# A change to a kernel

A Trainium2 kernel in raw Bass. Each change is traced through the code before it is run; then its result is given, and at the end why.

## The kernel

This version passes the check below. Parts that the changes do not touch are left out, as marked.

~~~python
from contextlib import ExitStack
# ... lines 2 to 7 stand in the diff
AX = mybir.AxisListType.X
P = 128
STEPS = 3
def capsule_routing(nc, r_seq, table, s_w, s_b, out):
    BATCH, SEQ = r_seq.shape
    ITEMS, D = table.shape
    K = s_w.shape[1] // D
    assert D == P and BATCH % P == 0 and s_b.shape[0] == K * D
    CHUNKS = BATCH // P
    SLOTS = 64
    HALVES = P // SLOTS
    TILES = P // HALVES
    PAIRS = TILES * HALVES
    COLS = PAIRS * K
    BLOCK = 8
    BLOCKS = TILES // BLOCK
    FILL = 4
# ... lines 25 to 27 left out
    GROUP = FILL * P
    GROUPS = -(-ITEMS // GROUP)
    STAGES = 8
# ... lines 31 to 81 stand in the diff
        slot_weight = sb("slot_weight", [P, HALVES, SLOTS])
        overflow = sb("overflow", [P, CHUNKS])
        overflow_any = sb("overflow_any", [P, 1])
        flag = sb("flag", [1, 1], I32)
# ... lines 86 to 91 stand in the diff
        newestT = sb("newestT", [P, P])
# ... lines 93 to 102 stand in the diff
        shifted = factor
        peak = sb("peak", [P, PAIRS])
        total = sb("total", [P, PAIRS])
        ratio = sb("ratio", [P, PAIRS])
# ... lines 107 to 120 stand in the diff
        bias_rep_ready = sem("bias_rep_ready")
        ones_ready = sem("ones_ready")
# ... lines 123 to 125 left out
        setup_out = sem("setup_out")
        slots_ready = sem("slots_ready")
        slotsT_ready = sem("slotsT_ready")
        index_ready = sem("index_ready")
# ... lines 130 to 136 stand in the diff
        caps_ps_ready = sem("caps_ps_ready")
        squares_ready = sem("squares_ready")
# ... lines 139 to 143 left out
        proj_ready = sem("proj_ready")
        logits_ready = sem("logits_ready")
        shifted_ready = sem("shifted_ready")
        expd_ready = sem("expd_ready")
        coef_ready = sem("coef_ready")
        match_in_ready = sem("match_in_ready")
        match_ready = sem("match_ready")
        match_shifted = sem("match_shifted")
        match_expd = sem("match_expd")
# ... lines 153 to 169 stand in the diff
        g_coef = coef[:, 0:HALF * K].rearrange("p (i k) -> p i k", k=K)
        g_exp = expd[:, 0:HALF * K].rearrange("p (i k) -> p i k", k=K)
        g_exponent = shifted[:, 0:HALF * K].rearrange("p (i k) -> p i k", k=K)
# ... lines 173 to 197 left out
        g_match_shifted = sem("g_match_shifted")
        g_match_expd = sem("g_match_expd")
# ... lines 200 to 206 stand in the diff
        def wanted(engine):
# ... lines 208 to 223 stand in the diff
            sp.dma_start(seq[:, :, :], r_seq.rearrange("(c p) s -> p c s", p=P)).then_inc(seq_in, 16)
            sp.dma_start(w[:, :], s_w).then_inc(params_in, 16)
            sp.dma_start(bias_row, s_b.unsqueeze(0)).then_inc(params_in, 16)
# ... lines 227 to 230 left out
            for g in range(GROUPS):
                parts, s = group_parts(g), g % STAGES
                if g >= STAGES:
                    sp.wait_ge(trans_full, fill_at[("table", g - STAGES)] + 1)
                sp.dma_start(stage[0:parts, s * GROUP:(s + 1) * GROUP],
                             table[g * GROUP:g * GROUP + parts * FILL, :].rearrange("(p j) d -> p (j d)", j=FILL)
                             ).then_inc(table_in[s], 16)
            for m in range(CHUNKS * STORES):
# ... lines 239 to 254 stand in the diff
            nc.gpsimd.memset(weight[:, :, :, :], 0.0).then_inc(zeroed, 1)
# ... lines 256 to 275 stand in the diff
                nc.gpsimd.indirect_dma_start(
                    out=newest[:, :], out_offset=None, in_=table,
                    in_offset=bass.IndirectOffsetOnAxis(ap=newest_index[:, c:c + 1], axis=0)
# ... lines 279 to 290 left out
        def _(act):
            def fill_out(n):
                act.wait_ge(trans_full, n + 1)
                f = fills[n]
                src = trans[n % 2]
# ... lines 296 to 311 stand in the diff
                nc.scalar.activation(expd[:, :], shifted[:, :], ACT.Exp).then_inc(match_expd, 1)
            act.wait_ge(wT_ps_ready, 1)
            nc.scalar.copy(wT[:, :], score[0][:, :]).then_inc(setup_out, 1)
            act.wait_ge(bias_ps_ready, 1)
# ... lines 316 to 336 stand in the diff
                    nc.scalar.activation(squares[:, :], caps_ps[:, :], ACT.Square).then_inc(squares_ready, 1)
                    act.wait_ge(norm_ready, v + 1)
                    nc.scalar.activation(length[:, :], norm[:, :], ACT.Ln, bias=tiny[:, 0:1]).then_inc(ln_ready, 1)
                    act.wait_ge(ln_ready, v + 1)
                    nc.scalar.activation(length[:, :], length[:, :], ACT.Exp, scale=0.5).then_inc(length_ready, 1)
                    if c >= 1:
                        for _ in range(GAPS[2 * i]):
                            score_out(c - 1, next(gap))
# ... lines 345 to 351 stand in the diff
                                nc.scalar.activation(expd[:, :], shifted[:, :], ACT.Exp).then_inc(expd_ready, 1)
# ... lines 353 to 357 left out
            with wanted(act):
                main_path_over(act)
                with act.Fori(0, BATCH) as n:
                    act.wait_ge(g_trans_ready, n + 1)
                    nc.scalar.copy(g_rowsT, trans[0][:, 0:HALF * P]).then_inc(g_rowsT_ready, 1)
                    for i in range(STEPS):
                        act.wait_ge(g_acc_ready, n * STEPS + (i + 1))
                        nc.scalar.copy(sums[:, 0:K], acc[:, 0:K]).then_inc(g_sums_ready, 1)
                        act.wait_ge(g_caps_ps_ready, n * STEPS + (i + 1))
                        nc.scalar.activation(squares[:, 0:K], caps_ps[:, 0:K], ACT.Square).then_inc(g_squares_ready, 1)
                        act.wait_ge(g_norm_ready, n * STEPS + (i + 1))
                        nc.scalar.activation(length[:, 0:K], norm[:, 0:K], ACT.Ln, bias=tiny[:, 0:1]
                                             ).then_inc(g_ln_ready, 1)
                        act.wait_ge(g_ln_ready, n * STEPS + (i + 1))
                        nc.scalar.activation(length[:, 0:K], length[:, 0:K], ACT.Exp, scale=0.5
                                             ).then_inc(g_length_ready, 1)
                        if i < STEPS - 1:
                            act.wait_ge(g_proj_ps_ready, n * (STEPS - 1) + (i + 1))
                            nc.scalar.copy(proj[:, 0:K], acc[:, 8:8 + K]).then_inc(g_proj_ready, 1)
                            act.wait_ge(g_shifted_ready, n * (STEPS - 1) + (i + 1))
                            nc.scalar.activation(g_exp, g_exponent, ACT.Exp).then_inc(g_expd_ready, 1)
                    act.wait_ge(g_match_shifted, n + 1)
                    nc.scalar.activation(expd[:, 0:K], shifted[:, 0:K], ACT.Exp).then_inc(g_match_expd, 1)
# ... lines 381 to 389 stand in the diff
            steps = [0]
            def then(ins):
                steps[0] += 1
                ins.then_inc(dve_done, 1)
                dve.wait_ge(dve_done, steps[0])
            def prepare(c):
# ... lines 396 to 401 left out
                nc.vector.tensor_copy(newest_index[:, c:c + 1], eff[:, SEQ - 1:SEQ]).then_inc(newest_index_ready, 1)
# ... lines 403 to 412 left out
                for h in range(HALVES):
# ... lines 414 to 416 left out
                    last = nc.vector.tensor_single_scalar(slot_weight[:, h, 1:SLOTS], top[:, 1:SLOTS], 0.0, ALU.is_ge)
                last.then_inc(slots_ready, 1)
# ... lines 419 to 421 left out
                for h in range(HALVES):
                    here = slice(h * SLOTS, (h + 1) * SLOTS)
                    last = nc.vector.tensor_copy(index[here, c, :], lists[here, h * TILES:(h + 1) * TILES])
                last.then_inc(index_ready, 1)
                for h in range(HALVES):
                    here = slice(h * SLOTS, (h + 1) * SLOTS)
# ... lines 428 to 433 stand in the diff
                                            1.0 / K).then_inc(weight_ready, 1)
            def squash(dst, v):
# ... lines 436 to 439 left out
                then(nc.vector.reciprocal(factor[:, :], factor[:, :]))
                then(nc.vector.tensor_tensor(factor[:, :], norm[:, :], factor[:, :], ALU.mult))
# ... lines 442 to 457 stand in the diff
                    elif i < STEPS - 1:
                        then(squash(caps, v))
                        nc.vector.tensor_tensor(caps_sum[:, :], caps_sum[:, :], caps[:, :], ALU.add
                                                ).then_inc(caps_ready, 1)
# ... lines 462 to 498 stand in the diff
                def settle(ins):
                    setup[0] += 1
                    ins.then_inc(g_setup_done, 1)
# ... lines 502 to 507 stand in the diff
                for c in range(CHUNKS):
                    settle(nc.vector.tensor_copy(raw, seq[:, c, :]))
# ... lines 510 to 512 left out
                    nc.vector.tensor_scalar(eff, eff, 0.0, float(ITEMS - 1), ALU.max, ALU.min).then_inc(g_listed, 1)
                    dve.wait_ge(g_listed_ps, c + 1)
                    for i, count in enumerate((P, REST)):
                        nc.vector.tensor_copy(g_index[0:count, i, c * P:(c + 1) * P],
                                              lists[0:count, i * P:(i + 1) * P])
                        last = nc.vector.tensor_copy(g_named[0:count, i, c * P:(c + 1) * P],
                                                     lists[0:count, (2 + i) * P:(3 + i) * P])
                    last.then_inc(g_lists_read, 1)
                    dve.wait_ge(g_lists_read, c + 1)
                with dve.Fori(0, BATCH) as n:
                    done = [0]
# ... lines 524 to 577 left out
                nc.vector.tensor_copy(total[:, 0:1], total[:, 0:1]).then_inc(g_final_ready, 1)
        @block.tensor
        def _(pe):
# ... lines 581 to 587 stand in the diff
                    for j in range(FILL):
                        at = (g % STAGES) * GROUP + j * D
# ... lines 590 to 599 stand in the diff
                if c >= 1:
                    pe.wait_ge(weight_ready, c)
                nc.tensor.transpose(lists[:, 0:P], slot_index[:, :, :].rearrange("p h s -> p (h s)"), ident[:, :])
                nc.tensor.transpose(lists[:, P:2 * P], slot_weight[:, :, :].rearrange("p h s -> p (h s)"), ident[:, :])
                nc.tensor.matmul(lists[0:1, 2 * P:3 * P], counts[:, 0:1], ident[:, :], start=True, stop=True
                                 ).then_inc(slotsT_ready, 1)
            def score_unit(c, j):
                u = c * UNITS + j
# ... lines 608 to 620 stand in the diff
            for k in range(K):
                last = nc.tensor.transpose(score[0][:, k * P:(k + 1) * P], w[:, k * D:(k + 1) * D], ident[:, :])
            last.then_inc(wT_ps_ready, 1)
            nc.tensor.matmul(score[1][:, :], ones[0:1, :], bias_row, start=True, stop=True
                             ).then_inc(bias_ps_ready, 1)
# ... lines 626 to 685 stand in the diff
                        for _ in range(GAPS[2 * i]):
                            score_unit(c - 1, next(gap))
# ... lines 688 to 715 stand in the diff
                main_path_over(pe)
                for c in range(CHUNKS):
# ... lines 718 to 720 left out
                    for i, part in enumerate((slice(0, P), slice(P, SEQ))):
                        count = part.stop - part.start
                        nc.tensor.transpose(lists[0:count, i * P:(i + 1) * P], eff[:, part], ident[:, :])
                        last = nc.tensor.transpose(lists[0:count, (2 + i) * P:(3 + i) * P], is_masked[:, part],
                                                   ident[:, :])
                    last.then_inc(g_listed_ps, 1)
                with pe.Fori(0, BATCH) as n:
                    pe.wait_ge(g_gathered, n * (16 * HALF) + 16 * HALF)
                    for i in range(HALF):
                        last = nc.tensor.transpose(trans[0][:, i * P:(i + 1) * P], g_rows[:, i * D:(i + 1) * D],
# ... lines 731 to 793 left out
~~~

## The check

Each version is built for the chip and then run in the instruction-level simulator with its race detector on. The run must end, and the outputs must be finite and agree with the reference within bounds. A version can fail by a data race, a semaphore race, a deadlock, NaN or inf, wrong values, a read of memory that it has not written, or a refusal by the build. The simulator fills memory that was never written with NaN and refuses most reads of bytes that still belong to an earlier tile.

## Change 1, to the kernel above

~~~diff
--- before.py
+++ after.py
@@ -2,6 +2,8 @@
 import concourse.bass as bass
 from concourse import mybir
 F32 = mybir.dt.float32
+F16 = mybir.dt.float16
+BF16 = mybir.dt.bfloat16
 I32 = mybir.dt.int32
 ALU = mybir.AluOpType
 ACT = mybir.ActivationFunctionType
@@ -31,51 +33,53 @@
     UNIT = 500
     UNITS = ITEMS // UNIT
     assert UNITS * UNIT == ITEMS
-    STORE = 5
+    STORE = 1
     STORES = UNITS // STORE
+    SLOTS_OUT = 5
+    PARTS = 2
+    PEAKS = 5
     GAPS = [7, 4, 6, 4, 4]
     assert sum(GAPS) == UNITS and STORES * STORE == UNITS
     def group_parts(g):
         return min(GROUP, ITEMS - g * GROUP) // FILL
     assert all(group_parts(g) * FILL == min(GROUP, ITEMS - g * GROUP) for g in range(GROUPS))
-    def table_fills(block):
-        lead = GROUPS - 3 * BLOCKS
-        return range(0, 4 + lead) if block < 0 else range(
-            min(GROUPS, 4 + lead + 3 * block), min(GROUPS, 4 + lead + 3 * (block + 1)))
-    fills = [("table", g) for g in table_fills(-1)]
-    for c in range(CHUNKS):
-        for blk in range(BLOCKS):
-            fills += [("items", c, blk * (BLOCK // FILL) + q) for q in range(BLOCK // FILL)]
-            if c == 0:
-                fills += [("table", g) for g in table_fills(blk)]
+    fills = [("table", g) for g in range(GROUPS)]
+    fills += [("items", c, q) for c in range(CHUNKS) for q in range(TILES // FILL)]
     fill_at = {f: n for n, f in enumerate(fills)}
-    assert len(fills) == GROUPS + CHUNKS * TILES // FILL
-    last_table_fill = fill_at[("table", GROUPS - 1)]
+    reader = ["act" if f[0] == "table" or f[2] % 2 == 0 else "dve" for f in fills]
+    def reads(engine, n):
+        return reader[:n + 1].count(engine)
     ctx = ExitStack()
     with ctx:
         def sb(name, shape, dt=F32):
             return ctx.enter_context(nc.sbuf_tensor(name, shape, dt))
-        def bank(name):
-            return ctx.enter_context(nc.psum_tensor(name, [P, 512], F32))
+        def bank(name, banks=1):
+            return ctx.enter_context(nc.psum_tensor(name, [P, banks * 512], F32))
         def sem(name):
             return ctx.enter_context(nc.semaphore(name))
         tableT = sb("tableT", [P, ITEMS])
-        rows = [sb(f"rows{i}", [P, TILES * D]) for i in range(2)]
-        rowsT = sb("rowsT", [P, TILES * P])
-        outst = sb("outst", [P, 2, STORE * UNIT])
-        stage = rows[1]
+        rows = sb("rows", [P, TILES * D])
+        split = sb("split", [P, TILES, PARTS, D], F16)
+        splitT = sb("splitT", [P, TILES, PARTS, P], F16)
+        outst = sb("outst", [P, SLOTS_OUT, STORE * UNIT])
+        stage = split[:, :, :, :].rearrange("p t i d -> p (t i d)").bitcast(F32)
         w = sb("w", [P, K * D])
         wT = sb("wT", [P, K * D])
         bias_col = sb("bias_col", [P, K])
         bias_all = sb("bias_all", [P, K * D])
         bias_rep = sb("bias_rep", [P, K, P])
+        ident16 = sb("ident16", [P, P], F16)
+        table_peak = sb("table_peak", [P, PEAKS + 1])
+        scale_row = sb("scale_row", [1, 4], I32)
+        scale = sb("scale", [P, 2])
         row0 = sb("row0", [P, 1])
         masked_u = sb("masked_u", [1, K * D])
         ident = sb("ident", [P, P])
         ones = sb("ones", [P, P])
         tiny = sb("tiny", [P, 1])
         seq = sb("seq", [P, CHUNKS, SEQ], I32)
-        raw, eff, is_masked, is_last, keys = (outst[:, 0, i * SEQ:(i + 1) * SEQ] for i in range(5))
+        scratch = outst[:, :, :].rearrange("p m n -> p (m n)")
+        raw, eff, is_masked, is_last, keys = (scratch[:, i * SEQ:(i + 1) * SEQ] for i in range(5))
         top = sb("top", [P, 1 + SLOTS])
         counts = sb("counts", [P, 2])
         slot_index = sb("slot_index", [P, HALVES, SLOTS])
@@ -86,6 +90,7 @@
         index = sb("index", [P, CHUNKS, TILES], I32)
         weight = sb("weight", [P, CHUNKS, TILES, HALVES])
         weight_k = sb("weight_k", [P, CHUNKS, PAIRS])
+        weight_kb = sb("weight_kb", [P, CHUNKS, PAIRS], BF16)
         masked_k = sb("masked_k", [1, CHUNKS, PAIRS])
         newest_index = sb("newest_index", [P, CHUNKS], I32)
         newest = sb("newest", [P, D])
@@ -93,10 +98,14 @@
         sums = sb("sums", [P, COLS])
         squares = sb("squares", [P, COLS])
         bias_row = squares[0:1, :]
-        coef = sb("coef", [P, COLS])
+        coef_parts = sb("coef_parts", [P, 2, COLS])
+        coef = coef_parts[:, 0, :]
+        coef_low = sb("coef_low", [P, COLS], BF16)
         caps = sb("caps", [P, COLS])
         caps_sum = sb("caps_sum", [P, COLS])
-        proj = sb("proj", [P, COLS])
+        proj_parts = sb("proj_parts", [P, 2, COLS])
+        proj = proj_parts[:, 0, :]
+        proj_low = sb("proj_low", [P, COLS], BF16)
         length = squares
         expd = squares
         factor = sb("factor", [P, COLS])
@@ -107,14 +116,25 @@
         final = [sb(f"final{i}", [P, P]) for i in range(2)]
         trans = [bank("trans0"), bank("trans1")]
         score = [bank("score0"), bank("score1")]
-        acc = bank("acc")
+        acc = bank("acc", 2)
         caps_ps = bank("caps_ps")
         norm = bank("norm")
-        lists = bank("lists")
+        lists = norm
         seq_in = sem("seq_in")
         params_in = sem("params_in")
         table_in = [sem(f"table_in{i}") for i in range(STAGES)]
-        gathered = [sem(f"gathered{i}") for i in range(2 * BLOCKS)]
+        gathered = [sem(f"gathered{i}") for i in range(BLOCKS)]
+        ident16_ready = sem("ident16_ready")
+        table_peak_ready = sem("table_peak_ready")
+        table_peak_ps_ready = sem("table_peak_ps_ready")
+        scale_row_ready = sem("scale_row_ready")
+        scale_ps_ready = sem("scale_ps_ready")
+        scale_ready = sem("scale_ready")
+        w_scaled = sem("w_scaled")
+        high_ready = sem("high_ready")
+        low_ready = sem("low_ready")
+        newestT_ready = sem("newestT_ready")
+        proj_copied = sem("proj_copied")
         newest_in = sem("newest_in")
         ident_ready = sem("ident_ready")
         zeroed = sem("zeroed")
@@ -130,7 +150,7 @@
         newest_index_ready = sem("newest_index_ready")
         weight_ready = sem("weight_ready")
         trans_full = sem("trans_full")
-        trans_read = sem("trans_read")
+        trans_read = {"act": sem("trans_read_act"), "dve": sem("trans_read_dve")}
         newestT_ps_ready = sem("newestT_ps_ready")
         acc_ready = sem("acc_ready")
         sums_ready = sem("sums_ready")
@@ -153,17 +173,18 @@
         final_ready = sem("final_ready")
         score_ready = sem("score_ready")
         score_read = sem("score_read")
-        stored = [sem("stored0"), sem("stored1")]
+        stored = [sem(f"stored{i}") for i in range(SLOTS_OUT)]
         overflow_ready = sem("overflow_ready")
         overflow_ps_ready = sem("overflow_ps_ready")
         flag_ready = sem("flag_ready")
         dve_done = sem("dve_done")
         HALF = 2
         REST = SEQ - P
-        g_index = rowsT[:, 0:HALF * BATCH].bitcast(I32).rearrange("p (i n) -> p i n", i=HALF)
-        g_named = rowsT[:, HALF * BATCH:2 * HALF * BATCH].rearrange("p (i n) -> p i n", i=HALF)
-        g_final = rowsT[:, 2 * HALF * BATCH:(2 * HALF + 1) * BATCH]
-        g_rows, g_rowsT = rows[0][:, 0:HALF * D], rows[0][:, HALF * D:2 * HALF * D]
+        words = splitT[:, :, :, :].rearrange("p t i d -> p (t i d)").bitcast(F32)
+        g_index = words[:, 0:HALF * BATCH].bitcast(I32).rearrange("p (i n) -> p i n", i=HALF)
+        g_named = words[:, HALF * BATCH:2 * HALF * BATCH].rearrange("p (i n) -> p i n", i=HALF)
+        g_final = words[:, 2 * HALF * BATCH:(2 * HALF + 1) * BATCH]
+        g_rows, g_rowsT = rows[:, 0:HALF * D], rows[:, HALF * D:2 * HALF * D]
         g_live = peak[:, 0:HALF]
         g_index_now = index[:, 0, 0:HALF]
         g_named_now = ratio[:, 64:64 + HALF]
@@ -200,7 +221,7 @@
         g_final_ready = sem("g_final_ready")
         g_score_ready = sem("g_score_ready")
         g_score_read = sem("g_score_read")
-        g_stored = [sem("g_stored0"), sem("g_stored1")]
+        g_stored = [sem(f"g_stored{i}") for i in range(SLOTS_OUT)]
         g_setup_done = sem("g_setup_done")
         g_dve_done = sem("g_dve_done")
         G_STEPS = 31
@@ -208,16 +229,23 @@
             engine.wait_ge(flag_ready, 1)
             return engine.If(engine.value_load(flag[0:1, 0:1], min_val=0, max_val=1) != 0)
         def main_path_over(engine):
-            for i in range(2):
-                engine.wait_ge(stored[i], 16 * (CHUNKS * STORES // 2))
+            for i in range(SLOTS_OUT):
+                engine.wait_ge(stored[i], 16 * (CHUNKS * STORES // SLOTS_OUT))
         def by_k(t, k):
-            return t[:, :].rearrange("p (n k) -> p n k", k=K)[:, :, k]
-        def tile_cols(t, n):
-            return t[:, n * HALVES * K:(n + 1) * HALVES * K]
+            return t.rearrange("p (n k) -> p n k", k=K)[:, :, k]
         def each_k(t):
-            return t[:, :].rearrange("p (n k) -> p n k", k=K)
+            return t.rearrange("p (n k) -> p n k", k=K)
         def over_k(t):
             return t.unsqueeze(2).to_broadcast([P, PAIRS, K])
+        def top_half(t):
+            return t.bitcast(BF16).rearrange("... (n two) -> ... n two", two=2)[..., 1]
+        HK = HALVES * K
+        acc_parts = acc[:, :].rearrange("p (t i c) -> p t i c", i=2, c=HK)
+        acc_sides = acc[:, :].rearrange("p (t i c) -> p t c i", i=2, c=HK)
+        def by_tile(t):
+            return t.rearrange("p (t c) -> p t c", c=HK)
+        rows_by_tile = rows[:, :].rearrange("p (t d) -> p t d", d=D)
+        assert BLOCK // FILL == 2
         block = ctx.enter_context(nc.Block())
         @block.sync
         def _(sp):
@@ -239,16 +267,16 @@
                 c, part = divmod(m, STORES)
                 sp.wait_ge(score_read, (m + 1) * STORE)
                 sp.dma_start(out[c * P:(c + 1) * P, part * STORE * UNIT:(part + 1) * STORE * UNIT],
-                             outst[:, m % 2, :]).then_inc(stored[m % 2], 16)
+                             outst[:, m % SLOTS_OUT, :]).then_inc(stored[m % SLOTS_OUT], 16)
             main_path_over(sp)
             with wanted(sp):
                 for m in range(CHUNKS * STORES):
                     c, part = divmod(m, STORES)
                     sp.wait_ge(g_score_read, (m + 1) * STORE)
                     sp.dma_start(out[c * P:(c + 1) * P, part * STORE * UNIT:(part + 1) * STORE * UNIT],
-                                 outst[:, m % 2, :]).then_inc(g_stored[m % 2], 16)
-                for i in range(2):
-                    sp.wait_ge(g_stored[i], 16 * (CHUNKS * STORES // 2))
+                                 outst[:, m % SLOTS_OUT, :]).then_inc(g_stored[m % SLOTS_OUT], 16)
+                for i in range(SLOTS_OUT):
+                    sp.wait_ge(g_stored[i], 16 * (CHUNKS * STORES // SLOTS_OUT))
         @block.gpsimd
         def _(pool):
             nc.gpsimd.memset(ident[:, :], 0.0).then_inc(zeroed, 1)
@@ -256,20 +284,21 @@
             pool.wait_ge(zeroed, 1)
             nc.gpsimd.affine_select(out=ident[:, :], in_=ident[:, :], compare_op=ALU.not_equal, fill=1.0, base=0,
                                     pattern=[[-1, P]], channel_multiplier=1).then_inc(ident_ready, 1)
+            pool.wait_ge(ident_ready, 1)
+            nc.gpsimd.tensor_copy(ident16[:, :], ident[:, :]).then_inc(ident16_ready, 1)
             pool.wait_ge(params_in, 64)
             nc.gpsimd.tensor_copy(bias_rep[:, :, :], bias_col[:, :].unsqueeze(2).to_broadcast([P, K, P])
                                   ).then_inc(bias_rep_ready, 1)
             for c in range(CHUNKS):
                 pool.wait_ge(index_ready, c + 1)
-                if c == 1:
-                    pool.wait_ge(trans_full, last_table_fill + 1)
-                if c >= 2:
-                    pool.wait_ge(acc_ready, STEPS * (c - 1))
                 for t in range(TILES):
+                    if c >= 1 and t % BLOCK == 0:
+                        pool.wait_ge(high_ready, (c - 1) * BLOCKS + t // BLOCK + 1)
+                        pool.wait_ge(low_ready, (c - 1) * BLOCKS + t // BLOCK + 1)
                     nc.gpsimd.indirect_dma_start(
-                        out=rows[c % 2][:, t * D:(t + 1) * D], out_offset=None, in_=table,
+                        out=rows[:, t * D:(t + 1) * D], out_offset=None, in_=table,
                         in_offset=bass.IndirectOffsetOnAxis(ap=index[:, c, t:t + 1], axis=0)
-                    ).then_inc(gathered[(c % 2) * BLOCKS + t // BLOCK], 16)
+                    ).then_inc(gathered[t // BLOCK], 16)
                 pool.wait_ge(newest_index_ready, c + 1)
                 if c >= 1:
                     pool.wait_ge(newestT_ps_ready, c)
@@ -296,16 +325,17 @@
                 if f[0] == "table":
                     m = FILL * group_parts(f[1])
                     nc.scalar.copy(tableT[:, f[1] * GROUP:f[1] * GROUP + m].rearrange("d (p j) -> d j p", j=FILL),
-                                   src[:, 0:m].rearrange("d (j p) -> d j p", j=FILL)).then_inc(trans_read, 1)
+                                   src[:, 0:m].rearrange("d (j p) -> d j p", j=FILL)).then_inc(trans_read["act"], 1)
                 else:
-                    nc.scalar.copy(rowsT[:, f[2] * FILL * P:(f[2] + 1) * FILL * P], src[:, :]).then_inc(trans_read, 1)
+                    nc.scalar.copy(splitT[:, f[2] * FILL:(f[2] + 1) * FILL, :, :].rearrange("p t i s -> p (t i s)"),
+                                   src[:, :].bitcast(F16)).then_inc(trans_read["act"], 1)
             def score_out(c, j):
                 u = c * UNITS + j
                 m = u // STORE
                 act.wait_ge(score_ready, u + 1)
-                if j % STORE == 0 and m >= 2:
-                    act.wait_ge(stored[m % 2], 16 * (m // 2))
-                nc.scalar.copy(outst[:, m % 2, (j % STORE) * UNIT:(j % STORE + 1) * UNIT],
+                if j % STORE == 0 and m >= SLOTS_OUT:
+                    act.wait_ge(stored[m % SLOTS_OUT], 16 * (m // SLOTS_OUT))
+                nc.scalar.copy(outst[:, m % SLOTS_OUT, (j % STORE) * UNIT:(j % STORE + 1) * UNIT],
                                score[u % 2][:, 0:UNIT]).then_inc(score_read, 1)
             def exp_match(c):
                 act.wait_ge(match_shifted, c + 1)
@@ -316,21 +346,28 @@
             nc.scalar.copy(bias_all[:, :], score[1][:, :]).then_inc(setup_out, 1)
             act.wait_ge(masked_ps_ready, 1)
             nc.scalar.copy(masked_u[:, :], norm[0:1, :]).then_inc(setup_out, 1)
-            n = 0
+            for g in range(GROUPS):
+                fill_out(g)
+            act.wait_ge(scale_ready, 1)
             for c in range(CHUNKS):
-                until = fill_at[("items", c, TILES // FILL - 1)] if c else last_table_fill
-                first = n
-                while n <= max(until, fill_at[("items", c, TILES // FILL - 1)]):
-                    fill_out(n)
-                    n += 1
-                    if c >= 1 and n == first + 2:
+                for blk in range(BLOCKS):
+                    act.wait_ge(gathered[blk], 16 * BLOCK * (c + 1))
+                    if c >= 1 and blk == 0:
+                        act.wait_ge(acc_ready, STEPS * c)
+                    here = slice(blk * BLOCK, (blk + 1) * BLOCK)
+                    nc.scalar.activation(split[:, here, 0, :], rows_by_tile[:, here, :], ACT.Copy, scale=scale[:, 0:1]
+                                         ).then_inc(high_ready, 1)
+                    if c >= 1 and blk == 1:
                         exp_match(c - 1)
+                    if blk >= 1:
+                        fill_out(fill_at[("items", c, (blk - 1) * BLOCK // FILL)])
+                fill_out(fill_at[("items", c, (BLOCKS - 1) * BLOCK // FILL)])
                 gap = iter(range(UNITS))
                 for i in range(STEPS):
                     v = c * STEPS + i
-                    act.wait_ge(acc_ready, v + 1)
-                    m = PAIRS if i == 0 else COLS
-                    nc.scalar.copy(sums[:, 0:m], acc[:, 0:m]).then_inc(sums_ready, 1)
+                    if i == 0:
+                        act.wait_ge(acc_ready, v + 1)
+                        nc.scalar.copy(sums[:, 0:PAIRS], acc[:, 0:PAIRS]).then_inc(sums_ready, 1)
                     act.wait_ge(caps_ps_ready, v + 1)
                     if c >= 1 and i == 0:
                         act.wait_ge(final_ready, c)
@@ -345,7 +382,7 @@
                     if i < STEPS - 1:
                         v = c * (STEPS - 1) + i
                         act.wait_ge(proj_ps_ready, v + 1)
-                        nc.scalar.copy(proj[:, :], acc[:, :]).then_inc(proj_ready, 1)
+                        nc.scalar.copy(proj, acc[:, 0:COLS]).then_inc(proj_copied, 1)
                         for x in range(GAPS[2 * i + 1]):
                             if x == 1:
                                 act.wait_ge(shifted_ready, v + 1)
@@ -381,9 +418,9 @@
                 for u in range(CHUNKS * UNITS):
                     m = u // STORE
                     act.wait_ge(g_score_ready, u + 1)
-                    if u % STORE == 0 and m >= 2:
-                        act.wait_ge(g_stored[m % 2], 16 * (m // 2))
-                    nc.scalar.copy(outst[:, m % 2, (u % STORE) * UNIT:(u % STORE + 1) * UNIT],
+                    if u % STORE == 0 and m >= SLOTS_OUT:
+                        act.wait_ge(g_stored[m % SLOTS_OUT], 16 * (m // SLOTS_OUT))
+                    nc.scalar.copy(outst[:, m % SLOTS_OUT, (u % STORE) * UNIT:(u % STORE + 1) * UNIT],
                                    score[u % 2][:, 0:UNIT]).then_inc(g_score_read, 1)
         @block.vector
         def _(dve):
@@ -428,6 +465,7 @@
                     last = nc.vector.tensor_copy(weight[here, c, :, h],
                                                  lists[here, P + h * TILES:P + (h + 1) * TILES])
                 then(last)
+                nc.vector.tensor_scalar_mul(weight_kb[:, c, :], weight[:, c, :, :].rearrange("p t h -> p (t h)"), 1.0 / K)
                 nc.vector.tensor_scalar_mul(weight_k[:, c, :], weight[:, c, :, :].rearrange("p t h -> p (t h)"), 1.0 / K)
                 nc.vector.tensor_scalar_mul(masked_k[0:1, c, :].rearrange("p (t h) -> p h t", h=HALVES),
                                             lists[0:1, 2 * P:3 * P].rearrange("p (h t) -> p h t", h=HALVES),
@@ -442,16 +480,81 @@
                 return nc.vector.tensor_tensor(dst[:, :], caps_ps[:, :], factor[:, :], ALU.mult)
             def shift(src):
                 then(nc.vector.reduce_max(peak[:, :], each_k(src), axis=AX))
-                return nc.vector.tensor_tensor(each_k(shifted), each_k(src), over_k(peak[:, :]), ALU.subtract)
+                return nc.vector.tensor_tensor(each_k(shifted[:, :]), each_k(src), over_k(peak[:, :]), ALU.subtract)
+            def cut(parts, low):
+                then(nc.vector.tensor_tensor(parts[:, 1, :], parts[:, 0, :], top_half(parts[:, 0, :]), ALU.subtract))
+                return nc.vector.tensor_tensor(low[:, :], parts[:, 1, :], top_half(parts[:, 1, :]), ALU.subtract)
+            def table_peak_of(m):
+                size = ITEMS // PEAKS
+                last_group = min(GROUPS - 1, ((m + 1) * size - 1) // GROUP)
+                dve.wait_ge(trans_read["act"], reads("act", fill_at[("table", last_group)]))
+                return nc.vector.tensor_reduce(out=table_peak[:, m:m + 1], in_=tableT[:, m * size:(m + 1) * size],
+                                               axis=AX, op=ALU.max, apply_absolute_value=True)
             nc.vector.memset(tiny[:, :], TINY)
             nc.vector.memset(ones[:, :], 1.0).then_inc(ones_ready, 1)
             dve.wait_ge(seq_in, 16)
             for c in range(CHUNKS):
                 prepare(c)
+                table_peak_of(c)
+            then(table_peak_of(CHUNKS))
+            nc.vector.reduce_max(table_peak[:, PEAKS:PEAKS + 1], table_peak[:, 0:PEAKS], axis=AX
+                                 ).then_inc(table_peak_ready, 1)
+            dve.wait_ge(table_peak_ps_ready, 1)
+            then(nc.vector.reduce_max(scale_row[0:1, 2:3].bitcast(F32), caps_ps[0:1, 0:P], axis=AX))
+            then(nc.vector.tensor_single_scalar(scale_row[0:1, 2:3], scale_row[0:1, 2:3], 23, ALU.logical_shift_right))
+            then(nc.vector.tensor_scalar_max(scale_row[0:1, 3:4], scale_row[0:1, 2:3], 64.0))
+            nc.vector.tensor_scalar(scale_row[0:1, 0:1], scale_row[0:1, 3:4], -1.0, 268.0, ALU.mult, ALU.add)
+            then(nc.vector.tensor_scalar_add(scale_row[0:1, 1:2], scale_row[0:1, 3:4], -14.0))
+            nc.vector.tensor_single_scalar(scale_row[0:1, 0:2], scale_row[0:1, 0:2], 23, ALU.logical_shift_left
+                                           ).then_inc(scale_row_ready, 1)
+            dve.wait_ge(scale_ps_ready, 1)
+            then(nc.vector.tensor_copy(scale[:, :], caps_ps[:, P:P + 2]))
+            dve.wait_ge(setup_out, 3)
+            nc.vector.tensor_scalar(w[:, :], w[:, :], scale[:, 1:2], None, ALU.mult).then_inc(scale_ready, 1)
+            nc.vector.tensor_scalar(wT[:, :], wT[:, :], scale[:, 1:2], None, ALU.mult).then_inc(w_scaled, 1)
             nc.vector.reduce_max(overflow_any[:, :], overflow[:, :], axis=AX).then_inc(overflow_ready, 1)
+            def attend(c):
+                dve.wait_ge(match_ready, c + 1)
+                shift(norm[:, :]).then_inc(match_shifted, 1)
+                dve.wait_ge(match_expd, c + 1)
+                nc.vector.reduce_sum(total[:, :], each_k(expd[:, :]), axis=AX)
+                then(nc.vector.tensor_tensor(factor[:, :], expd[:, :], caps[:, :], ALU.mult))
+                nc.vector.reciprocal(ratio[:, :], total[:, :])
+                then(nc.vector.reduce_sum(peak[:, :], each_k(factor[:, :]), axis=AX))
+                if c >= 2:
+                    dve.wait_ge(score_ready, (c - 1) * UNITS)
+                nc.vector.tensor_tensor(final[c % 2][:, :].rearrange("e (h t) -> e h t", h=HALVES),
+                                        peak[:, :].rearrange("e (t h) -> e h t", h=HALVES),
+                                        ratio[:, :].rearrange("e (t h) -> e h t", h=HALVES), ALU.mult
+                                        ).then_inc(final_ready, 1)
+            def fill_out(n):
+                q = fills[n][2]
+                dve.wait_ge(trans_full, n + 1)
+                nc.vector.tensor_copy(splitT[:, q * FILL:(q + 1) * FILL, :, :].rearrange("p t i s -> p (t i s)"),
+                                      trans[n % 2][:, :].bitcast(F16)).then_inc(trans_read["dve"], 1)
             for c in range(CHUNKS):
+                for blk in range(BLOCKS):
+                    dve.wait_ge(high_ready, c * BLOCKS + blk + 1)
+                    here = slice(blk * BLOCK, (blk + 1) * BLOCK)
+                    nc.vector.scalar_tensor_tensor(split[:, here, 1, :], rows_by_tile[:, here, :], scale[:, 0:1],
+                                                   split[:, here, 0, :], ALU.mult, ALU.subtract
+                                                   ).then_inc(low_ready, 1)
+                    if c >= 1 and blk == 0:
+                        attend(c - 1)
+                    if blk >= 1:
+                        fill_out(fill_at[("items", c, (blk - 1) * BLOCK // FILL + 1)])
+                fill_out(fill_at[("items", c, (BLOCKS - 1) * BLOCK // FILL + 1)])
+                dve.wait_ge(newestT_ps_ready, c + 1)
+                nc.vector.tensor_copy(newestT[:, :].rearrange("d (t h) -> d h t", h=HALVES),
+                                      lists[:, 0:P].rearrange("d (h t) -> d h t", h=HALVES)).then_inc(newestT_ready, 1)
+                if c == 0:
+                    dve.wait_ge(overflow_ps_ready, 1)
+                    nc.vector.tensor_scalar_min(flag[:, :], lists[0:1, P:P + 1], 1.0).then_inc(flag_ready, 1)
                 for i in range(STEPS):
                     v = c * STEPS + i
+                    if i > 0:
+                        dve.wait_ge(acc_ready, v + 1)
+                        nc.vector.reduce_sum(by_tile(sums[:, :]), acc_sides, axis=AX).then_inc(sums_ready, 1)
                     dve.wait_ge(norm_ready, v + 1)
                     if i == 0:
                         squash(caps_sum, v).then_inc(caps_ready, 1)
@@ -462,37 +565,23 @@
                     else:
                         then(squash(caps, v))
                     if i < STEPS - 1:
-                        dve.wait_ge(logits_ready, c * (STEPS - 1) + i + 1)
-                        shift(caps_ps).then_inc(shifted_ready, 1)
-                        dve.wait_ge(expd_ready, c * (STEPS - 1) + i + 1)
-                        then(nc.vector.reduce_sum(total[:, :], each_k(expd), axis=AX))
+                        x = c * (STEPS - 1) + i + 1
+                        dve.wait_ge(proj_copied, x)
+                        cut(proj_parts, proj_low).then_inc(proj_ready, 1)
+                        dve.wait_ge(logits_ready, x)
+                        then(nc.vector.reduce_sum(by_tile(shifted[:, :]), acc_sides, axis=AX))
+                        then(nc.vector.tensor_tensor(shifted[:, :], shifted[:, :], caps_ps[:, :], ALU.add))
+                        shift(shifted[:, :]).then_inc(shifted_ready, 1)
+                        dve.wait_ge(expd_ready, x)
+                        then(nc.vector.reduce_sum(total[:, :], each_k(expd[:, :]), axis=AX))
                         then(nc.vector.reciprocal(ratio[:, :], total[:, :]))
                         then(nc.vector.tensor_tensor(ratio[:, :], ratio[:, :],
                                                      weight[:, c, :, :].rearrange("p t h -> p (t h)"), ALU.mult))
-                        nc.vector.tensor_tensor(each_k(coef), each_k(expd), over_k(ratio[:, :]), ALU.mult
-                                                ).then_inc(coef_ready, 1)
-                dve.wait_ge(newestT_ps_ready, c + 1)
-                if c == 0:
-                    dve.wait_ge(overflow_ps_ready, 1)
-                then(nc.vector.tensor_copy(newestT[:, :].rearrange("d (t h) -> d h t", h=HALVES),
-                                           lists[:, 3 * P:4 * P].rearrange("d (h t) -> d h t", h=HALVES)))
-                if c == 0:
-                    nc.vector.tensor_scalar_min(flag[:, :], lists[0:1, 0:1], 1.0).then_inc(flag_ready, 1)
-                nc.vector.tensor_tensor(each_k(factor), each_k(caps), over_k(newestT[:, :]), ALU.mult
+                        then(nc.vector.tensor_tensor(each_k(coef), each_k(expd[:, :]), over_k(ratio[:, :]), ALU.mult))
+                        cut(coef_parts, coef_low).then_inc(coef_ready, 1)
+                nc.vector.tensor_tensor(each_k(factor[:, :]), each_k(caps[:, :]), over_k(newestT[:, :]), ALU.mult
                                         ).then_inc(match_in_ready, 1)
-                dve.wait_ge(match_ready, c + 1)
-                shift(norm).then_inc(match_shifted, 1)
-                dve.wait_ge(match_expd, c + 1)
-                nc.vector.reduce_sum(total[:, :], each_k(expd), axis=AX)
-                then(nc.vector.tensor_tensor(factor[:, :], expd[:, :], caps[:, :], ALU.mult))
-                nc.vector.reciprocal(ratio[:, :], total[:, :])
-                then(nc.vector.reduce_sum(peak[:, :], each_k(factor), axis=AX))
-                if c >= 2:
-                    dve.wait_ge(score_ready, (c - 1) * UNITS)
-                nc.vector.tensor_tensor(final[c % 2][:, :].rearrange("e (h t) -> e h t", h=HALVES),
-                                        peak[:, :].rearrange("e (t h) -> e h t", h=HALVES),
-                                        ratio[:, :].rearrange("e (t h) -> e h t", h=HALVES), ALU.mult
-                                        ).then_inc(final_ready, 1)
+            attend(CHUNKS - 1)
             with wanted(dve):
                 main_path_over(dve)
                 setup = [0]
@@ -502,6 +591,8 @@
                     dve.wait_ge(g_setup_done, setup[0])
                 nc.vector.memset(g_live, 0.0)
                 nc.vector.memset(g_index, 0)
+                nc.vector.tensor_scalar(w[:, :], w[:, :], scale[:, 0:1], None, ALU.mult)
+                nc.vector.tensor_scalar(wT[:, :], wT[:, :], scale[:, 0:1], None, ALU.mult)
                 settle(nc.vector.memset(g_named, 1.0))
                 nc.vector.memset(g_live[:, 0:1], 1.0)
                 settle(nc.vector.memset(g_live[0:REST, 1:2], 1.0))
@@ -581,7 +672,7 @@
             def fill(n):
                 f = fills[n]
                 if n >= 2:
-                    pe.wait_ge(trans_read, n - 1)
+                    pe.wait_ge(trans_read[reader[n - 2]], reads(reader[n - 2], n - 2))
                 if f[0] == "table":
                     g, parts = f[1], group_parts(f[1])
                     pe.wait_ge(table_in[g % STAGES], 16 * (g // STAGES + 1))
@@ -590,10 +681,10 @@
                         last = nc.tensor.transpose(trans[n % 2][:, j * parts:(j + 1) * parts],
                                                    stage[0:parts, at:at + D], ident[0:parts, 0:parts])
                 else:
-                    for j in range(FILL):
-                        t = f[2] * FILL + j
-                        last = nc.tensor.transpose(trans[n % 2][:, j * P:(j + 1) * P],
-                                                   rows[f[1] % 2][:, t * D:(t + 1) * D], ident[:, :])
+                    dst = trans[n % 2][:, :].bitcast(F16)
+                    for j in range(FILL * PARTS):
+                        last = nc.tensor.transpose(dst[:, j * P:(j + 1) * P],
+                                                   split[:, f[2] * FILL + j // PARTS, j % PARTS, :], ident16[:, :])
                 last.then_inc(trans_full, 1)
             def slots_back(c):
                 pe.wait_ge(slots_ready, c + 1)
@@ -608,13 +699,20 @@
                 if j == 0:
                     pe.wait_ge(final_ready, c + 1)
                 if u == 0:
-                    pe.wait_ge(trans_read, last_table_fill + 1)
+                    pe.wait_ge(trans_read["act"], GROUPS)
                 if u >= 2:
                     pe.wait_ge(score_read, u - 1)
                 nc.tensor.matmul(score[u % 2][:, 0:UNIT], final[c % 2][:, :], tableT[:, j * UNIT:(j + 1) * UNIT],
                                  start=True, stop=True).then_inc(score_ready, 1)
-            def tile(t, c):
-                return rows[c % 2][:, t * D:(t + 1) * D]
+            def tile_products(lhs, parts, low):
+                for t in range(TILES):
+                    here = slice(t * HK, (t + 1) * HK)
+                    two = top_half(parts[:, :, here])
+                    nc.tensor.matmul(acc_parts[:, t, :, :], lhs[:, t, 0, :], two, start=True, stop=False)
+                    nc.tensor.matmul(acc_parts[:, t, :, :], lhs[:, t, 1, :], two, start=False, stop=False)
+                    last = nc.tensor.matmul(acc_parts[:, t, 1, :], lhs[:, t, 0, :], low[:, here],
+                                            start=False, stop=True)
+                return last
             pe.wait_ge(ident_ready, 1)
             pe.wait_ge(params_in, 64)
             pe.wait_ge(ones_ready, 1)
@@ -626,60 +724,69 @@
             nc.tensor.matmul(norm[0:1, :], row0[:, 0:1], w[:, :], start=True, stop=False)
             nc.tensor.matmul(norm[0:1, :], ones[0:1, 0:1], bias_row, start=False, stop=True
                              ).then_inc(masked_ps_ready, 1)
+            pe.wait_ge(setup_out, 3)
             slots_back(0)
-            n = 0
-            for _ in table_fills(-1):
-                fill(n)
-                n += 1
+            for g in range(GROUPS):
+                fill(g)
+                if g % 7 == 5 and g // 7 < CHUNKS - 1:
+                    slots_back(g // 7 + 1)
+            pe.wait_ge(table_peak_ready, 1)
+            nc.tensor.matmul(caps_ps[0:1, 0:P], table_peak[:, PEAKS:PEAKS + 1], ident[:, :], start=True, stop=True
+                             ).then_inc(table_peak_ps_ready, 1)
+            pe.wait_ge(scale_row_ready, 1)
+            nc.tensor.matmul(caps_ps[:, P:P + 2], ones[0:1, :], scale_row[0:1, 0:2].bitcast(F32), start=True, stop=True
+                             ).then_inc(scale_ps_ready, 1)
             for c in range(CHUNKS):
                 pe.wait_ge(weight_ready, c + 1)
+                if c == 0:
+                    pe.wait_ge(ident16_ready, 1)
                 for blk in range(BLOCKS):
-                    pe.wait_ge(gathered[(c % 2) * BLOCKS + blk], 16 * BLOCK * (c // 2 + 1))
+                    pe.wait_ge(high_ready, c * BLOCKS + blk + 1)
+                    pe.wait_ge(low_ready, c * BLOCKS + blk + 1)
                     for t in range(blk * BLOCK, (blk + 1) * BLOCK):
-                        last = nc.tensor.matmul(acc[:, t * HALVES:(t + 1) * HALVES], tile(t, c),
-                                                weight_k[:, c, t * HALVES:(t + 1) * HALVES], start=True, stop=True)
+                        cols = slice(t * HALVES, (t + 1) * HALVES)
+                        for part in range(PARTS):
+                            last = nc.tensor.matmul(acc[:, cols], split[:, t, part, :], weight_kb[:, c, cols],
+                                                    start=(part == 0), stop=(part == PARTS - 1))
                     if blk == BLOCKS - 1:
                         last.then_inc(acc_ready, 1)
-                    for _ in range(BLOCK // FILL):
-                        fill(n)
-                        n += 1
-                    if c == 0:
-                        if blk < CHUNKS - 1:
-                            slots_back(blk + 1)
-                        for _ in table_fills(blk):
-                            fill(n)
-                            n += 1
+                    for q in range(blk * BLOCK // FILL, (blk + 1) * BLOCK // FILL):
+                        fill(fill_at[("items", c, q)])
+                    if c >= 1 and blk == 0:
+                        pe.wait_ge(match_in_ready, c)
+                        nc.tensor.matmul(norm[:, :], ones[:, :], factor[:, :], start=True, stop=True
+                                         ).then_inc(match_ready, 1)
                 pe.wait_ge(newest_in, 16 * (c + 1))
                 if c == 0:
                     pe.wait_ge(weight_ready, CHUNKS)
-                nc.tensor.transpose(lists[:, 3 * P:4 * P], newest[:, :], ident[:, :]).then_inc(newestT_ps_ready, 1)
+                else:
+                    pe.wait_ge(match_shifted, c)
+                nc.tensor.transpose(lists[:, 0:P], newest[:, :], ident[:, :]).then_inc(newestT_ps_ready, 1)
                 if c == 0:
                     pe.wait_ge(overflow_ready, 1)
-                    nc.tensor.matmul(lists[0:1, 0:1], ones[:, 0:1], overflow_any[:, 0:1], start=True, stop=True
+                    nc.tensor.matmul(lists[0:1, P:P + 1], ones[:, 0:1], overflow_any[:, 0:1], start=True, stop=True
                                      ).then_inc(overflow_ps_ready, 1)
                 gap = iter(range(UNITS))
                 for i in range(STEPS):
                     v = c * STEPS + i
                     if i > 0:
                         pe.wait_ge(coef_ready, c * (STEPS - 1) + i)
-                        for t in range(TILES):
-                            last = nc.tensor.matmul(tile_cols(acc, t), tile(t, c), tile_cols(coef, t),
-                                                    start=True, stop=True)
-                        last.then_inc(acc_ready, 1)
+                        tile_products(split, coef_parts, coef_low).then_inc(acc_ready, 1)
                     pe.wait_ge(sums_ready, v + 1)
                     if c == 0 and i == 0:
-                        pe.wait_ge(setup_out, 3)
+                        pe.wait_ge(w_scaled, 1)
                     for k in range(K):
-                        dst, wk = by_k(caps_ps, k), slice(k * D, (k + 1) * D)
-                        nc.tensor.matmul(dst, w[:, wk], sums[:, 0:PAIRS] if i == 0 else by_k(sums, k),
+                        dst, wk = by_k(caps_ps[:, :], k), slice(k * D, (k + 1) * D)
+                        nc.tensor.matmul(dst, w[:, wk], sums[:, 0:PAIRS] if i == 0 else by_k(sums[:, :], k),
                                          start=True, stop=False)
                         nc.tensor.matmul(dst, bias_all[:, wk], weight_k[:, c, :] if i == 0 else by_k(coef, k),
                                          start=False, stop=False)
                         last = nc.tensor.matmul(dst, masked_u[0:1, wk], masked_k[0:1, c, :], start=False, stop=True)
                     last.then_inc(caps_ps_ready, 1)
                     pe.wait_ge(squares_ready, v + 1)
-                    if c >= 1 and i == 0:
-                        pe.wait_ge(match_shifted, c)
+                    if i == 0:
+                        pe.wait_ge(newestT_ready, c + 1)
+                        pe.wait_ge(flag_ready, 1)
                     nc.tensor.matmul(norm[:, :], ones[:, :], squares[:, :], start=True, stop=True
                                      ).then_inc(norm_ready, 1)
                     if c >= 1:
@@ -688,28 +795,26 @@
                     if i < STEPS - 1:
                         pe.wait_ge(caps_ready, c * (STEPS - 1) + i + 1)
                         for k in range(K):
-                            last = nc.tensor.matmul(by_k(acc, k), wT[:, k * D:(k + 1) * D], by_k(caps_sum, k),
+                            last = nc.tensor.matmul(by_k(acc[:, 0:COLS], k), wT[:, k * D:(k + 1) * D],
+                                                    by_k(caps_sum[:, :], k),
                                                     start=True, stop=True)
                         last.then_inc(proj_ps_ready, 1)
                         if c == 0 and i == 0:
                             pe.wait_ge(bias_rep_ready, 1)
                         for k in range(K):
-                            nc.tensor.matmul(by_k(caps_ps, k), bias_rep[:, k, :], by_k(caps_sum, k),
-                                             start=(k == 0), stop=False, skip_group_check=True)
+                            nc.tensor.matmul(by_k(caps_ps[:, :], k), bias_rep[:, k, :], by_k(caps_sum[:, :], k),
+                                             start=True, stop=True)
                         pe.wait_ge(proj_ready, c * (STEPS - 1) + i + 1)
                         if i == 0:
-                            pe.wait_ge(trans_read, fill_at[("items", c, TILES // FILL - 1)] + 1)
-                        for t in range(TILES):
-                            last = nc.tensor.matmul(tile_cols(caps_ps, t), rowsT[:, t * P:(t + 1) * P],
-                                                    tile_cols(proj, t), start=False, stop=(t == TILES - 1),
-                                                    skip_group_check=True)
-                        last.then_inc(logits_ready, 1)
+                            for engine, done in trans_read.items():
+                                pe.wait_ge(done, reads(engine, fill_at[("items", c, TILES // FILL - 1)]))
+                        tile_products(splitT, proj_parts, proj_low).then_inc(logits_ready, 1)
                         if c >= 1:
                             for _ in range(GAPS[2 * i + 1]):
                                 score_unit(c - 1, next(gap))
-                pe.wait_ge(match_in_ready, c + 1)
-                nc.tensor.matmul(norm[:, :], ones[:, :], factor[:, :], start=True, stop=True
-                                 ).then_inc(match_ready, 1)
+            pe.wait_ge(match_in_ready, CHUNKS)
+            nc.tensor.matmul(norm[:, :], ones[:, :], factor[:, :], start=True, stop=True
+                             ).then_inc(match_ready, 1)
             for j in range(UNITS):
                 score_unit(CHUNKS - 1, j)
             with wanted(pe):
~~~

### Trace

**Step 1. The hunks in order.**
- Constants: F16/BF16; `STORE` 5→1; `SLOTS_OUT`, `PARTS`, `PEAKS`. Fills become all tables, then all items, with `reader` choosing act or dve.
- Buffers: one `rows`, f16 `split`/`splitT`, `stage` a view of `split`, `outst` of 5 slots, scale buffers, `weight_kb`, `coef_parts`, `proj_parts`, bf16 lows.
- PSUM: `acc` takes 2 banks; `lists = norm`.
- Semaphores: 8 `gathered`, split `trans_read`, 5 `stored`, and the scale/high/low/`newestT_ready`/`proj_copied` set.
- Gated-path views, output waits, helpers `top_half`, `acc_parts`, `acc_sides`.
- SP: slot modulo 5. Pool: `ident16`, one `rows` behind `high_ready`/`low_ready`.
- ACT: f16 fill copies, high part, step-0 sums only, `proj_copied`.
- DVE: peak and scale, low part, `attend` moved, `newestT` copy and flag moved earlier, `cut`, sums and logits from `acc_sides`; gated path rescales `w`.
- PE: f16 transposes, `tile_products`, peak matmuls, match one chunk later, newest transpose to `lists[:, 0:P]`, overflow to `lists[0:1, P:P+1]`.

**Step 2. Sizes.** The numbers are TILES 64, PAIRS 128, and K = 4 from the 512-column bank. UNITS = 7+4+6+4+4 = 25, so ITEMS = 12500 and GROUPS = 25. `PEAKS` = 5 with `table_peak_of(CHUNKS)` last gives CHUNKS 4. SBUF loses 32 KiB of rows and 10 KiB of `outst`, and gains 32 KiB of `split` plus about 7 KiB, so it shrinks. PSUM: 2+2+2+1+1 = 8 banks, exactly all of them.

**Step 3. Does `stage` inside `split` get overwritten early?** Stage uses 8*512 = 4096 of 8192 fp32 words. ACT runs `fill_out(g)` for all 25 groups, each after `trans_full`, before its first high part. DVE writes part 1 only after `high_ready`. The stage reads are finished by then.

**Step 4. Setup deadlock?** `slots_back(1..3)` stand after g = 5, 12, 19. `table_peak_of(0..3)` need groups 4, 9, 14, 19, and the last needs 24. DVE needs group 4 before `prepare(1)`, and PE asks for `slots_ready` 2 after group 5. For chunk 3, `table_peak_of(2)` needs group 14, before 19. All progress.

**Step 5. Scale values.** With biased exponent E, the words are (268-E)<<23 and (E-14)<<23, i.e. 2^(141-E) and 2^(E-141), product 1. The peak becomes less than 2^15, inside fp16. `w` and `wT` are scaled by the inverse after `setup_out` 3, and PE waits `w_scaled` before using them. The gated path multiplies both back by `scale[:, 0:1]`. Values agree.

**Step 6. Rows and gathers.** Pool for c = 1, block 0 waits high and low ≥ 1; for c = 3, block 7 it waits for 24. ACT waits `gathered[blk]` at 128, 256, 384, 512; no later gather on that semaphore is issued before the earlier total was met. ACT overwrites `split` only after `acc_ready` ≥ 3c, which follows PE's last product and all transposes in PE order. DVE and `splitT` follow through `high_ready`.

**Step 7. Transpose banks.** Item fill n = 25+16c+q: even q goes to `trans[1]` for ACT, odd q to `trans[0]` for DVE. PE fill q needs q-2 read by that same engine. At block b ACT reads q = 2b-2 and DVE reads 2b-1 after the highs and lows PE also needs. In block 1 of c ≥ 1, ACT's `exp_match` needs `match_shifted`, which needs PE's match matmul of block 0, which needs only block 0. No cycle. Each 2-byte transpose fills 128 aligned even columns.

**Step 8. Products.** Tile t has 16 columns, so 32 tiles fill a bank and none straddles. Matmul 1 starts 16 columns, matmul 2 adds to 16, matmul 3 adds to the 8 of side 1. Each tile's group finishes before the next `start=True` clears the bits, so sums are right. The side-0 columns never see `stop=True` in their own pattern; on the chip `last_mm` has no effect per the Trainium skill's PSUM page, but the group check is not printed. That stays a risk.

**Step 9. `sums_ready` from two engines.** ACT gives v = 0, DVE gives v = 1, 2. DVE waits `acc_ready` 2, which PE reaches only after its wait on `sums_ready` 1. At c = 1 ACT waits `acc_ready` 4, again behind PE's wait for 3. Increments are ordered.

**Step 10. Norm bank shared with lists.** `slots_back(0)` follows `setup_out` 3, later ones follow `weight_ready`. The newest transpose waits `weight_ready` CHUNKS for c = 0 and `match_shifted` c otherwise. The norm matmul of step 0 waits `newestT_ready` and `flag_ready`. These guard the whole bank on the PE side.

**Step 11. Is the overflow matmul ordered against the `newestT` copy?** For c = 0 PE issues the transpose `.then_inc(newestT_ps_ready, 1)`, then `pe.wait_ge(overflow_ready, 1)`, then the matmul into `lists[0:1, P:P+1]`. DVE now does `dve.wait_ge(newestT_ps_ready, c + 1)`, reads `lists[:, 0:P]`, and only afterwards has `dve.wait_ge(overflow_ps_ready, 1)`. The removed code had that wait before the copy. `overflow_ready` comes from DVE's setup, long before, so it orders nothing here; PE waits nothing later from DVE until `newestT_ready`, which stands after the overflow matmul. Hence PE's write to partition 0 and DVE's read of partitions 0-127 are free to overlap, in different columns of one 2 KiB bank. The Trainium skill's PSUM page says a TensorE write with a VectorE read on one bank × quadrant at once raises `PSUM_COLLISION`, disjoint columns included. Nothing closes this.

**Step 12. Remaining places.** Output: 100 stores over 5 slots is 20 each, and ACT waits 16*(m//5) before reuse. `attend(3)` waits `score_ready` 50, matching `final[1]` of chunk 1. `proj_parts` and `coef_parts` are rewritten only after PE's reads, through `proj_ps_ready` and `norm_ready`. The sum of `acc_sides` and `caps_ps` takes one PSUM operand per instruction.

**Step 13. Weighing.** Dataflow, counts and values hold. The unordered PE write and DVE read in the norm bank at chunk 0 exists on every schedule as a missing order, though the bytes differ, so it depends on a bank-level check. The group check of step 8 is less likely. The forecast is a data race by bank conflict.

Verdict before the run: it fails with a data race (chance of passing: 32 in 100).

### Result

The version failed with a data race.

~~~text
PsumBankConflict: PSUM bank conflict (core 0): DVE READ(norm) and the earlier PE WRITE(norm) both use PSUM bank 7, partitions 0-31, and nothing orders them: the earlier instruction is PE instruction #379 and engine DVE is only synchronized with PE instructions through #378.
Prior Instruction I-4005 :  PE Matmult wait:S[overflow_ready]>=1 out=[dt.float32@norm_set+128:[[512, 1], [1, 1]]] in=[dt.float32@overflow_any_set:[[1, 128], [1, 1]], dt.float32@ones_set:[[128, 128], [1, 1]]] start_tensor_calc=True stop_tensor_calc=True tile_size=(128, 32) tile_position=(0, 0)  update:S[overflow_ps_ready]++1
Current Instruction I-2733 : DVE TensorCopy wait:S[newestT_ps_ready]>=1 out=[dt.float32@newestT_set:[[128, 128], [1, 2], [2, 64]]] in=[dt.float32@norm_set:[[512, 128], [1, 128]]]  update:S[newestT_ready]++1
~~~

## Trying a fix

Step 11 found this fault. PE #379, I-4005, is the overflow matmul into `norm_set+128` that increments `overflow_ps_ready`; DVE's I-2733 is the `newestT` copy, waiting only for `newestT_ps_ready` 1, hence known through PE #378. Both use bank 7, partitions 0-31. The `overflow_ps_ready` wait must precede that copy.

~~~diff
--- before.py
+++ after.py
@@ -546,8 +546,9 @@
                 fill_out(fill_at[("items", c, (BLOCKS - 1) * BLOCK // FILL + 1)])
                 dve.wait_ge(newestT_ps_ready, c + 1)
+                if c == 0:
+                    dve.wait_ge(overflow_ps_ready, 1)
                 nc.vector.tensor_copy(newestT[:, :].rearrange("d (t h) -> d h t", h=HALVES),
                                       lists[:, 0:P].rearrange("d (h t) -> d h t", h=HALVES)).then_inc(newestT_ready, 1)
                 if c == 0:
-                    dve.wait_ge(overflow_ps_ready, 1)
                     nc.vector.tensor_scalar_min(flag[:, :], lists[0:1, P:P + 1], 1.0).then_inc(flag_ready, 1)
                 for i in range(STEPS):
~~~

At chunk 0 both PE writes to the bank finish before DVE reads it, and the next norm matmul still waits for `newestT_ready` and `flag_ready`. No deadlock arises: the overflow matmul needs only `overflow_ready`, incremented in DVE's setup. No buffer or count changes. The remaining risks are the group flags in `tile_products`, whose side-0 columns never see `stop=True`, and the left-out gated lines, now that `lists` is `norm`; both seem less likely than a pass. Chance of passing: 85 in 100.

The patched version passed the check.

The run confirms that the moved wait removes the reported conflict and that no other fault stops the check; the patched version was not run on a chip. It cures the fault and gives up only the overlap of the chunk 0 copy with the overflow matmul. The cause's "must precede that copy" is too strong: PE could instead wait for `newestT_ready` before the overflow matmul.

## Why change 1 failed

The deciding rule is in the message and the Trainium skill's PSUM page: a bank × quadrant is shared whatever the columns. Before the change DVE waited for both `newestT_ps_ready` and `overflow_ps_ready` ahead of the copy when `c == 0`, which protected the same pattern on `lists`. By that page, on a chip an overlap raises `PSUM_COLLISION` and the reader mostly gets wrong data. That is not run here.

The trace in hindsight. Step 11 decided it and matches the message. Its clause "PE waits nothing later from DVE until `newestT_ready`" overlooks `pe.wait_ge(w_scaled, 1)`, but DVE raised that in its setup and PE takes it after the overflow matmul, so it orders nothing here. Step 10 is false in "These guard the whole bank on the PE side": the chunk 0 overflow matmul writes that bank with no wait on the DVE copy. The other numbers that bear on the case recount correctly, among them groups 4, 9, 14, 19, 24, the waits of 24, 512 and 50, and 32 tiles per bank. Step 8 left the group check open; the patched version keeps `tile_products` unchanged and passes, so that check accepts it. CHUNKS 4 in step 2 was inferred from `PEAKS`, since the shapes are not printed.

To carry over. When a PSUM read is moved ahead of a wait, or tiles come to share a bank, list every PE write to that bank × quadrant issued after the increment the reader waits for. Each must be ordered before or after the read; disjoint columns do not separate them. The same holds for any two of TensorE, VectorE and ScalarE that access one bank × quadrant.
